# A change to a kernel

A Trainium2 kernel in Tile for eight cores. Each change is traced through the code before it is run; then its result is given, and at the end why.

## The inputs

From the reference program:

~~~python
kernel_name = 'mk_seq_preln_d2_jaxref_r4_616591'
~~~

The reference program's inputs, by name, type and shape, before any split over the cores:

~~~text
L0_attn_x: bfloat16 [4, 512, 1024]
L0_ffn_W_base: bfloat16 [1024, 1024]
L0_ffn_b_base: bfloat16 [1024]
L0_ffn_W_gate: bfloat16 [8, 1024]
L0_ffn_A: bfloat16 [8, 16, 1024]
L0_ffn_B: bfloat16 [8, 1024, 16]
L1_attn_wq_a: bfloat16 [256, 1024]
L1_attn_q_a_ln_w: bfloat16 [256]
L1_attn_wq_b: bfloat16 [4096, 256]
L1_attn_wkv_a: bfloat16 [128, 1024]
L1_attn_kv_a_ln_w: bfloat16 [64]
L1_attn_wkv_b: bfloat16 [6144, 64]
L1_attn_wo: bfloat16 [1024, 4096]
L1_ffn_W: bfloat16 [1024, 1024]
L1_ffn_b: bfloat16 [1024]
L1_ffn_A: bfloat16 [8, 16, 1024]
L1_ffn_B: bfloat16 [8, 1024, 16]
L1_ffn_router_W: bfloat16 [8, 1024]
L1_ffn_router_b: bfloat16 [8]
~~~

## The kernel

This version passes the check below. Parts that the changes do not touch are left out, as marked.

~~~python
import contextlib
import math
import ml_dtypes
import numpy as np
import concourse.bass as bass
from concourse import mybir
BF = mybir.dt.bfloat16
FH = mybir.dt.float16
F32 = mybir.dt.float32
I32 = mybir.dt.int32
ACT = mybir.ActivationFunctionType
ALU = mybir.AluOpType
AX = mybir.AxisListType
C4 = 11
GROUP = [list(range(8))]
SM_SCALE = 128 ** -0.5 * (0.1 * math.log(128.0) + 1.0) ** 2
W8 = ("core_a", "core_b", "hbm")
def input_shard_spec():
    return {
        "L0_ffn_W_base": (W8, None),
        "L0_ffn_W_gate": (None, W8),
        "L0_ffn_A": (None, None, W8),
# ... lines 23 to 33 left out
def _rope_tables():
    dim, base, factor = 64, 10000.0, 128.0
    def corr(r):
        return dim * math.log(2048 / (r * 2 * math.pi)) / (2 * math.log(base))
    low = max(math.floor(corr(32.0)), 0)
    high = min(math.ceil(corr(1.0)), dim - 1)
    hi = high + 0.001 if low == high else float(high)
    ramp = np.clip((np.arange(dim // 2, dtype=np.float32) - low) / (hi - low), 0.0, 1.0)
    keep = 1.0 - ramp
    extra = 1.0 / base ** (np.arange(0, dim, 2, dtype=np.float32) / dim)
    inv = extra / factor * (1.0 - keep) + extra * keep
    fr = np.outer(np.arange(512, dtype=np.float32), inv)
    emb = np.concatenate([fr, fr], -1)
    return np.cos(emb).astype(np.float32), np.sin(emb).astype(np.float32)
def _tables():
# ... lines 49 to 64 left out
    cb = np.concatenate([np.eye(128), pm, selg.reshape(128, 640)], 1).astype(ml_dtypes.bfloat16)
    m64 = np.zeros((128, 4, 16), np.float32)
    par = np.zeros((128, 128), np.float32)
    for i in range(128):
        h, q = i // 16, i % 16
        m64[i, h // 2, q] = 1.0
        par[i, (h % 2) * 64:(h % 2) * 64 + 64] = 1.0
    ch = np.concatenate([np.eye(128), m64.reshape(128, 64), par], 1).astype(np.float16)
    selr = np.zeros((128, 16), np.float32)
    selr[p, p % 16] = 1.0
    pair = np.zeros((128, 128), np.float32)
    pair[p, p % 64] = 0.5
    pair[p, p % 64 + 64] = 0.5
    noti = np.tile(1.0 - np.eye(4).reshape(1, 16), (128, 1))
    i2 = np.zeros((128, 2), np.float32)
    i2[:2] = np.eye(2)
    cf = np.concatenate([selr, pair, noti, i2], 1).astype(np.float32)
    cos, sin = _rope_tables()
    pf = np.zeros((8, 128, 386), np.float32)
    mk = np.zeros((8, 128, 128), np.float32)
    q = p % 16
    for r in range(8):
        pos = np.tile(8 * np.arange(64) + r, 2)
# ... lines 88 to 101 left out
def kernel(tc, ins, outs):
# ... lines 103 to 106 left out
    cb_d, ch_d, cf_d = nc.inline_tensor(cb_np, "tab_cb"), nc.inline_tensor(ch_np, "tab_ch"), nc.inline_tensor(cf_np, "tab_cf")
    pf_d, mk_d = nc.inline_tensor(pf_np, "tab_pf"), nc.inline_tensor(mk_np, "tab_mk")
    V, S, G, T = nc.vector, nc.scalar, nc.gpsimd, nc.tensor
    def bc(ap, shape):
        return ap.to_broadcast(shape)
    with tc.sbuf_pool(name="keep", bufs=1) as kp, tc.psum_pool(name="ps", bufs=2) as ps, \
            tc.sbuf_pool(name="wk", bufs=2) as wk:
        def ps_s():
            return ps.tile([128, 512], F32, name="s", tag="s", bufs=3)
        def ps_a(shape, dt):
            return ps.tile(shape, dt, name="a", tag="a")
        def ps_o(shape, dt=F32):
            return ps.tile(shape, dt, name="o", tag="o", bufs=1)
        def ps_f(shape, dt=F32):
            return ps.tile(shape, dt, name="f", tag="f", bufs=2)
        def c4(dt, cols, name):
            return wk.tile([128, cols], dt, name=name, tag="c4", bufs=C4)
        gr = kp.tile([128, 1024], F32, name="gr")
        w0 = kp.tile([128, 8, 1288], BF, name="w0")
        qa = kp.tile([128, 8, 448], BF, name="qa")
        wq = kp.tile([128, 8, 2, 768], FH, name="wq")
        wov = kp.tile([128, 8, 2, 1024], FH, name="wov")
        w1 = kp.tile([128, 8, 1288], BF, name="w1")
        kall = kp.tile([128, 2, 8, 128], FH, name="kall")
        rall = kp.tile([2, 2, 8, 8], F32, name="rall")
        e16 = kp.tile([128, 8192], BF, name="e16")
        won = e16[:, 0:4096].rearrange("p (b v) -> p b v", b=8)
        woT = e16[:, 4096:8192].rearrange("p (h d) -> p h d", h=4)
        yall = [e16[:].rearrange("p (r d) -> p r d", r=8),
                wq[:].rearrange("p r a f -> p (r a f)")[:, 0:8192].bitcast(BF).rearrange("p (r d) -> p r d", r=8)]
        kp2 = gr[:].bitcast(FH).rearrange("p (t a k) -> p t a k", t=2, a=8)
        oT = w0[:].rearrange("p r f -> p (r f)")[:, 0:4096].bitcast(FH).rearrange("p (t h k) -> p t h k", t=2, h=16)
        cb = kp.tile([128, 960], BF, name="cb")
        ch = kp.tile([128, 320], FH, name="ch")
        cf = kp.tile([128, 162], F32, name="cf")
        pf = kp.tile([128, 386], F32, name="pf")
        mk = kp.tile([128, 128], BF, name="mk")
        x = kp.tile([128, 2, 1024], F32, name="x")
        idb, pmx, selg = cb[:, 0:128], cb[:, 128:320], cb[:, 320:960].rearrange("p (k c) -> p k c", k=10)
        idh, m64, par = ch[:, 0:128], ch[:, 128:192], ch[:, 192:320]
        selr, pairm, noti, id2 = cf[:, 0:16], cf[:, 16:144], cf[:, 144:160], cf[0:2, 160:162]
        cosq, sinq, cosk, sink, mwt = pf[:, 0:128], pf[:, 128:256], pf[:, 256:320], pf[:, 320:384], pf[:, 384:386]
        def rsqrt(dst, src, eps, k):
            q_ = wk.tile([128, 4, 4], F32, name="rsq", bufs=6)
            v, y, a, z = (q_[:, j, 0:k] for j in range(4))
            V.tensor_scalar(v, src, eps, 256.0, op0=ALU.add, op1=ALU.mult)
            V.tensor_scalar(y.bitcast(I32), v.bitcast(I32), -0.5, 1597463007.0, op0=ALU.mult, op1=ALU.add)
            for src_, dst_, cst in ((y, z, 3.0), (z, dst, 12.0)):
                if k == 1:
                    V.scalar_tensor_tensor(a, v, src_, src_, op0=ALU.mult, op1=ALU.mult)
                else:
                    V.tensor_tensor(a, v, src_, op=ALU.mult)
                    V.tensor_tensor(a, a, src_, op=ALU.mult)
                V.scalar_tensor_tensor(dst_, a, cst, src_, op0=ALU.subtract, op1=ALU.mult)
        with tc.collective(replica_groups=GROUP, sems=13,
                           shared_outs=[t[:] for t in (gr, w0, qa, wq, wov, w1, kall, rall, e16)]) as cc:
            sems = list(cc.sems)
            def bcast(k, dst, src, pat):
                inc = cc.remote_dma_broadcast_einops(dst, src, remote_sem=sems[k], repeat=pat)
                cc.wait_inc(sems[k], inc, acquire=[dst])
            xA = c4(BF, 2048, "xA")[:].rearrange("p (n l) -> p n l", n=4)
            xB = c4(BF, 2048, "xB")[:].rearrange("p (t l) -> p t l", t=2)
            xv = ins["L0_attn_x"].rearrange("b (c r) l -> r c b l", r=8)[bass.ds(pid, 1)].rearrange("o c b l -> (o c) b l")
            for lh in range(2):
                nc.sync.dma_start(out=xA[lh * 64:(lh + 1) * 64], in_=xv[:, :, lh * 512:(lh + 1) * 512])
            nc.scalar.dma_start(out=cf[:], in_=cf_d[:, :])
            nc.scalar.dma_start(out=ch[:], in_=ch_d[:, :])
            nc.scalar.dma_start(out=cb[:], in_=cb_d[:, :])
            n0 = c4(BF, 1664, "n0")
            n1 = c4(BF, 1536, "n1")
            n2_ = c4(BF, 2048, "n2")
            W0n, A0n, B0n, qan, kan = n0[:, 0:1024], n0[:, 1024:1152], n0[:, 1152:1280], n0[:, 1280:1536], n0[:, 1536:1664]
            W1n, A1n, B1n, gn = n1[:, 0:1024], n1[:, 1024:1152], n1[:, 1152:1280], n1[0:8, 1280:1536]
# ... lines 180 to 197 left out
            qw16 = kp.tile([128, 2], BF, name="qw16")
            nc.sync.dma_start(out=qw16[:], in_=ins["L1_attn_q_a_ln_w"].rearrange("(b p) -> p b", p=128))
            nc.sync.dma_start(out=won, in_=ins["L1_attn_wo"].rearrange("(b p) v -> p b v", p=128))
            bia = kp.tile([1, 2, 1024], BF, name="bia")
# ... lines 202 to 205 left out
            kw16 = kp.tile([128, 64], BF, name="kw16")
            nc.sync.dma_start(out=kw16[:], in_=ins["L1_attn_kv_a_ln_w"][:].unsqueeze(0).to_broadcast([128, 64]))
            rb16 = kp.tile([2, 8], BF, name="rb16")
            nc.sync.dma_start(out=rb16[:], in_=ins["L1_ffn_router_b"][:].unsqueeze(0).to_broadcast([2, 8]))
            nc.sync.dma_start(out=W1n, in_=ins["L1_ffn_W"][:, :])
            nc.sync.dma_start(out=A1n, in_=ins["L1_ffn_A"].rearrange("e r d -> (e r) d"))
            nc.sync.dma_start(out=B1n.rearrange("p (e r) -> p e r", e=8), in_=ins["L1_ffn_B"].rearrange("e o r -> o e r"))
            ones = kp.tile([1, 128], BF, name="ones")
            G.memset(ones[:], 1.0)
            lhz = wk.tile([128, 512], BF, name="lhz", tag="pp", bufs=4)
            V.memset(lhz[:], 0.0)
            pz = ps_f([128, 512])
            for _ in range(20):
                T.matmul(pz[:], lhz[:, 0:128], lhz[:], start=True, stop=True, skip_group_check=True)
            warm = kp.tile([1, 1], F32, name="warm")
            G.memset(warm[:], 0.0)
            S.activation(warm[:], warm[:], ACT.Exp)
            early = contextlib.ExitStack()
            early.enter_context(tc.manual_schedule(engines={mybir.EngineType.PE, mybir.EngineType.Pool}))
            st = wk.tile([128, 4, 6], F32, name="st", bufs=1)
            mv = wk.tile([128, 4, 2], F32, name="mv", bufs=1)
            for n in range(4):
                V.bn_stats(st[:, n], xA[:, n])
                V.bn_aggr(mv[:, n], st[:, n])
            me = wk.tile([128, 4, 2], F32, name="me", bufs=1)
            V.tensor_copy(me[:, :, 0], mv[:, :, 0])
            V.tensor_tensor(me[:, :, 1], mv[:, :, 0], mv[:, :, 0], op=ALU.mult)
            V.tensor_tensor(me[:, :, 1], me[:, :, 1], mv[:, :, 1], op=ALU.add)
            pst = ps_o([128, 8])
            T.matmul(pst[:], pairm, me[:].rearrange("p n k -> p (n k)"), start=True, stop=True)
            mr = wk.tile([128, 4, 2], F32, name="mr", bufs=1)
            V.tensor_copy(mr[:], pst[:].rearrange("p (n k) -> p n k", k=2))
            m2 = wk.tile([128, 4], F32, name="m2", bufs=1)
            V.tensor_tensor(m2[:], mr[:, :, 0], mr[:, :, 0], op=ALU.mult)
            V.tensor_tensor(m2[:], mr[:, :, 1], m2[:], op=ALU.subtract)
            rsqrt(mr[:, :, 1], m2[:], 1e-5, 4)
            hA = c4(FH, 2048, "hA")[:].rearrange("p (n l) -> p n l", n=4)
            psg = ps_o([64, 512])
            k = 0
            for n in range(3, -1, -1):
                w = 4 - n
                V.tensor_scalar(hA[:, n], xA[:, n], mr[:, n, 0:1], mr[:, n, 1:2], op0=ALU.subtract, op1=ALU.mult)
                prod = c4(FH, 2048, "prod")[:].rearrange("p (j l) -> p j l", j=4)
                V.tensor_tensor(prod[:, 0:w], bc(hA[:, n:n + 1], [128, w, 512]), hA[:, n:4], op=ALU.mult)
                base = sum(4 - j for j in range(n))
                for j in range(w):
                    T.matmul(psg[:], selg[:, base + j], prod[:, j], start=(k == 0), stop=(k == 9))
                    k += 1
            gs = c4(F32, 1024, "gs")
            S.copy(gs[0:16, 0:512], psg[0:16])
            V.tensor_copy(gs[0:16, 512:1024], psg[32:48])
            bcast(0, gr[:], gs[0:16, :], "R p f -> S (R p) f")
            hT = c4(FH, 2048, "hT")[:].rearrange("p (a j n c) -> p a j n c", a=2, j=4, n=4)
            for j in range(4):
                pt = ps_a([128, 4, 2, 64], FH)
                for n in range(4):
                    T.transpose(pt[:, n].rearrange("p a c -> p (a c)"), hA[:, n, j * 128:(j + 1) * 128], idh)
                S.copy(hT[:, :, j].rearrange("p a n c -> p n a c"), pt[:])
            s1 = c4(BF, 1288, "s1")
# ... lines 265 to 270 left out
            T.transpose(pt[:, 128:256], A0n, idb)
            T.transpose(pt[:, 256:264], gn[:, 0], idb[0:8, 0:8])
            T.transpose(pt[:, 264:272], gn[:, 1], idb[0:8, 0:8])
            V.tensor_copy(s1[:, 1024:1288], pt[:, 0:264])
            bcast(1, w0[:], s1[:, 0:1288], "R p f -> S p R f")
            s5 = c4(BF, 1288, "s5")
            V.tensor_copy(s5[:, 1280:1288], pt[:, 264:272])
            s2 = wk.tile([128, 448], BF, name="s2", tag="pp", bufs=4)
            pt = ps_a([128, 1024], BF)
            for b in range(2):
                T.transpose(pt[:, b * 128:(b + 1) * 128], qan[:, b], idb)
            S.copy(s2[:, 0:256], pt[:, 0:256])
            pk = ps_a([128, 192], F32)
            T.matmul(pk[:], kan, pmx, start=True, stop=True)
            V.tensor_copy(s2[:, 256:448], pk[:])
            bcast(2, qa[:], s2[:], "R p f -> S p R f")
            qw = kp.tile([128, 2], F32, name="qw")
# ... lines 288 to 291 left out
            for lb in range(2):
                pq, pr_ = ps_s(), ps_f([128, 256])
                for h in range(4):
                    lw = qbn[:, h, lb * 128:(lb + 1) * 128]
                    T.matmul(pq[:, h * 128:(h + 1) * 128], lw, qrhs[:, h, 0:128], start=True, stop=True)
                    T.matmul(pr_[:, h * 64:64 + h * 64], lw, qrhs[:, h, 128:192], start=True, stop=True)
                S.activation(s3[:, lb, 0:512], pq[:], ACT.Copy, scale=qw[:, lb:lb + 1])
                V.tensor_scalar(s3[:, lb, 512:768], pr_[:], qw[:, lb:lb + 1], None, op0=ALU.mult)
            bcast(3, wq[:], s3, "R p a f -> S p R a f")
            s4_ = []
            def prep_wov(pr):
                if pr == 0:
                    s4_.append(c4(FH, 2048, "s4")[:].rearrange("p (a f) -> p a f", a=2))
                s4 = s4_[0]
                for hh in range(2):
                    h = pr * 2 + hh
                    pt = ps_a([128, 1024], BF)
                    for b in range(8):
                        T.transpose(pt[:, b * 128:(b + 1) * 128], won[:, b, h * 128:(h + 1) * 128], idb)
                    (V.tensor_copy if h % 2 else S.copy)(woT[:, h], pt[:])
                for half in range(2):
                    po = ps_f([128, 512])
                    for hh in range(2):
                        T.matmul(po[hh * 64:(hh + 1) * 64, :], wvn[:, pr * 2 + hh],
                                 woT[:, pr * 2 + hh, half * 512:(half + 1) * 512], start=True, stop=True)
                    S.copy(s4[:, pr, half * 512:(half + 1) * 512], po[:])
            def prep_w1():
                pt = ps_a([128, 1024], BF)
                for b in range(8):
                    T.transpose(pt[:, b * 128:(b + 1) * 128], W1n[:, b * 128:(b + 1) * 128], idb)
                S.copy(s5[:, 0:1024], pt[:])
                pt = ps_a([128, 1024], BF)
                T.transpose(pt[:, 0:128], B1n, idb)
                T.transpose(pt[:, 128:256], A1n, idb)
                V.tensor_copy(s5[:, 1024:1280], pt[:, 0:256])
# ... lines 327 to 330 left out
            mx = wk.tile([128, 8, 4], F32, name="mx", bufs=1)
            V.tensor_reduce(mx[:], gv, axis=AX.X, op=ALU.max)
            e = wk.tile([128, 2, 8, 16], F32, name="e", bufs=1)
            em = lambda k: e[:, k].rearrange("p b (m n) -> p b m n", m=4)
            en = lambda k: e[:, k].rearrange("p b (m n) -> p b n m", m=4)
            V.tensor_tensor(em(0), pg[:].rearrange("p b (m n) -> p b m n", m=4), bc(mx[:].unsqueeze(2), [128, 8, 4, 4]), op=ALU.subtract)
            S.activation(e[:, 0], e[:, 0], ACT.Exp, scale=1.0 / math.sqrt(512.0))
            se = wk.tile([128, 8, 4], F32, name="se", bufs=1)
            V.tensor_reduce(se[:], en(0), axis=AX.X, op=ALU.add)
            V.reciprocal(se[:], se[:])
            V.tensor_tensor(em(1), em(0), bc(se[:].unsqueeze(2), [128, 8, 4, 4]), op=ALU.mult)
            V.tensor_scalar(e[:, 1, :, 0:16:5], e[:, 1, :, 0:16:5], 1.0, None, op0=ALU.add)
            P2 = wk.tile([128, 8, 16, 2], FH, name="P2", bufs=1)
            for d in range(2):
                V.tensor_copy(P2[:, :, :, d], e[:, 1])
            hTv = hT.rearrange("p a j n c -> p (a j) n c")
            st0 = [wk.tile([128, 2, 6], F32, name="lnst", bufs=4) for _ in range(2)]
            for b2 in range(2):
                pm_ = [ps_s(), ps_s()]
                for t in range(2):
                    T.matmul(pm_[t][:], idb, xB[:, t, b2 * 512:(b2 + 1) * 512], start=True, stop=False, skip_group_check=True)
                for bb in range(4):
                    b = b2 * 4 + bb
                    tmp = wk.tile([128, 1024], FH, name="tmp", tag="pp", bufs=4)
                    (G if b in (2, 5) else V).tensor_tensor(tmp[:].rearrange("p (m n c d) -> p (m n) c d", m=4, n=4, d=2).rearrange("p (m n) c d -> p m n (c d)", m=4).rearrange("p m n (c d) -> p m n c d", d=2),
                                    bc(P2[:, b].rearrange("p (m n) d -> p m n d", m=4).unsqueeze(3), [128, 4, 4, 32, 2]),
                                    bc(hTv[:, b].unsqueeze(2), [128, 4, 4, 64]).rearrange("p m n (c d) -> p m n c d", d=2), op=ALU.mult)
                    tv = tmp[:].rearrange("p (m t k) -> p m t k", m=4, t=2)
                    for t in range(2):
                        for m in range(4):
                            T.matmul(pm_[t][:, bb * 128:(bb + 1) * 128], tv[:, m, t], idh, start=False, stop=(m == 3), skip_group_check=True)
                for t in range(2):
                    V.bn_stats(st0[t][:, b2], pm_[t][:])
                    S.copy(x[:, t, b2 * 512:(b2 + 1) * 512], pm_[t][:])
            def layer_norm_T(t, s_=None, fill=None):
                lt = c4(FH, 2048, "lnh")
                h_, hT_ = lt[:, 0:1024], lt[:, 1024:2048].rearrange("p (b k) -> p b k", b=8)
                if s_ is None:
                    s_ = wk.tile([128, 2, 6], F32, name="lnst", bufs=4)
                    for k_ in range(2):
                        V.bn_stats(s_[:, k_], x[:, t, k_ * 512:(k_ + 1) * 512])
                mv_ = wk.tile([128, 4], F32, name="lnmv", bufs=4)
                V.bn_aggr(mv_[:, 0:2], s_[:])
                rsqrt(mv_[:, 2:3], mv_[:, 1:2], 1e-5, 1)
                V.scalar_tensor_tensor(mv_[:, 3:4], mv_[:, 0:1], -1.0, mv_[:, 2:3], op0=ALU.mult, op1=ALU.mult)
                S.activation(h_[:, 512:1024], x[:, t, 512:1024], ACT.Identity, scale=mv_[:, 2:3], bias=mv_[:, 3:4])
                V.tensor_scalar(h_[:, 0:512], x[:, t, 0:512], mv_[:, 0:1], mv_[:, 2:3], op0=ALU.subtract, op1=ALU.mult)
                if fill is not None:
                    fill()
                pt_ = ps_a([128, 8, 128], FH)
                for b_ in range(8):
                    T.transpose(pt_[:, b_], h_[:, b_ * 128:(b_ + 1) * 128], idh)
                V.tensor_copy(hT_[:, 0:4], pt_[:, 0:4])
                S.copy(hT_[:, 4:8], pt_[:, 4:8])
                return hT_
            def ffn0(t, h1):
                pl = ps_a([128, 136], F32)
                for b in range(8):
                    T.matmul(pl[:], h1[:, b], w0[:, b, 1152:1288], start=(b == 0), stop=(b == 7))
                lg = wk.tile([128, 4, 8], F32, name="lg", bufs=4)
                lg0, m8, ge, rw = (lg[:, j] for j in range(4))
                V.tensor_copy(lg0, pl[:, 128:136])
                V.max(m8, lg0)
                V.tensor_scalar(ge, lg0, m8[:, 1:2], None, op0=ALU.is_ge)
                V.tensor_scalar(lg0, lg0, m8[:, 0:1], None, op0=ALU.subtract)
                S.activation(lg0, lg0, ACT.Exp)
                V.tensor_tensor(rw, lg0, ge, op=ALU.mult)
                sm = wk.tile([128, 1], F32, name="sm", bufs=4)
                V.tensor_reduce(sm[:], rw, axis=AX.X, op=ALU.add)
                V.reciprocal(sm[:], sm[:])
                V.tensor_scalar(rw, rw, sm[:], None, op0=ALU.mult)
                tw = wk.tile([128, 2, 128], FH, name="tw")
                V.tensor_tensor(tw[:, 0].rearrange("p (e r) -> p e r", e=8), pl[:, 0:128].rearrange("p (e r) -> p e r", e=8),
                                bc(rw.unsqueeze(2), [128, 8, 16]), op=ALU.mult)
                pf_ = [ps_s(), ps_s()]
                for half in range(2):
                    o_ = pf_[half][:]
                    for b in range(8):
                        T.matmul(o_, h1[:, b], w0[:, half * 4:half * 4 + 4, b * 128:(b + 1) * 128], start=(b == 0), stop=False)
                    T.matmul(o_, ones[:], bia[:, 0, half * 512:(half + 1) * 512], start=False, stop=False)
                pt = ps_a([128, 128], FH)
                T.transpose(pt[:], tw[:, 0], idh)
                S.copy(tw[:, 1], pt[:])
                for half in range(2):
                    T.matmul(pf_[half][:], tw[:, 1], w0[:, half * 4:half * 4 + 4, 1024:1152], start=False, stop=True)
                for half in range(2):
                    hs = slice(half * 512, (half + 1) * 512)
                    V.tensor_tensor(x[:, t, hs], pf_[half][:], x[:, t, hs], op=ALU.add)
            def latents(t, h2):
                pl = ps_f([128, 448])
                for b in range(8):
                    T.matmul(pl[:], h2[:, b], qa[:, b], start=(b == 0), stop=(b == 7))
                ss = wk.tile([128, 4], F32, name="ss")
                sj = wk.tile([128, 256], FH, name="sj", bufs=1)
                S.activation(sj[:, 0:64], pl[:, 256:320], ACT.Square, scale=1.0 / 8, accum_out=ss[:, 0:1])
                S.activation(sj[:], pl[:, 0:256], ACT.Square, scale=1.0 / 16, accum_out=ss[:, 1:2])
                k1 = wk.tile([128, 2, 64], F32, name="k1", bufs=1)
                V.tensor_tensor(k1[:, 0], pl[:, 320:384], cosk, op=ALU.mult)
                V.tensor_tensor(k1[:, 1], pl[:, 384:448], sink, op=ALU.mult)
                nat = wk.tile([128, 384], FH, name="nat", bufs=1)
                V.tensor_tensor(nat[:, 64:128], k1[:, 0], k1[:, 1], op=ALU.add)
                rsqrt(ss[:, 2:4], ss[:, 0:2], 1e-6, 2)
                V.scalar_tensor_tensor(nat[:, 0:64], pl[:, 256:320], ss[:, 2:3], kw16[:], op0=ALU.mult, op1=ALU.mult)
                S.activation(nat[:, 128:384], pl[:, 0:256], ACT.Copy, scale=ss[:, 3:4])
                lat = wk.tile([128, 3, 128], FH, name="lat")
                pt = ps_a([128, 3, 128], FH)
                for j in range(3):
                    T.transpose(pt[:, j], nat[:, j * 128:(j + 1) * 128], idh)
                V.tensor_copy(lat[:, 0], pt[:, 0])
                bcast(6 + t, kall[:, t], lat[:, 0], "R p f -> S p R f")
                S.copy(lat[:, 1:3], pt[:, 1:3])
                return lat[:, 1:3]
            def queries(t, hg, ql):
                qt = c4(FH, 2048, "qt")
                q = qt[:, 0:1024].rearrange("p (a h q) -> p h a q", a=8, h=8)
# ... lines 446 to 449 left out
                def main_pe(rr):
                    pq = hold[rr] = ps_f([128, 512])
                    for h in range(4):
                        for lb in range(2):
                            T.matmul(pq[:, h * 128:(h + 1) * 128], wq[:, hg * 2 + rr, lb, h * 128:(h + 1) * 128], ql[:, lb], start=(lb == 0), stop=(lb == 1))
                def main_v(rr):
                    V.tensor_tensor(q[:, rr * 4:rr * 4 + 4], v(hold[rr][:], 4), b4(cosq, 4), op=ALU.mult)
                def rot_pe():
                    pq = hold[2] = ps_f([128, 512])
                    for k in range(4):
                        for lb in range(2):
                            T.matmul(pq[:, k * 128:(k + 1) * 128], wq[:, hg * 2 + k // 2, lb, 512 + k % 2 * 128:640 + k % 2 * 128], ql[:, lb], start=(lb == 0), stop=(lb == 1))
                def rot_v():
                    V.tensor_tensor(v(t2, 4), v(hold[2][:], 4), b4(sinq, 4), op=ALU.mult)
                def add(rr):
                    for k in range(2):
                        dst = q[64:128, rr * 4 + k:rr * 4 + 4:2]
                        (G if k else V).tensor_tensor(dst, dst, v(t2[k * 64:(k + 1) * 64, rr * 256:(rr + 1) * 256], 2), op=ALU.add)
                chunks = [[lambda: rot_pe()],
                          [lambda: main_pe(0), lambda: rot_v()],
                          [lambda: main_pe(1), lambda: main_v(0), lambda: add(0)],
                          [lambda: main_v(1), lambda: add(1)]]
                return qt[:, 0:1024].rearrange("p (a k) -> p a k", a=8), chunks
            def values(t):
                ve = c4(FH, 1536, "veo")[:].rearrange("p (a f) -> p a f", a=8)
                G.memset(ve[:, :, 0:64], 0.0)
                G.memset(ve[:, :, 128:192], 0.0)
                V.tensor_copy(kp2[:, t].rearrange("p a (r c) -> p a r c", r=8), kall[:, t].rearrange("p r (a c) -> p a r c", a=8))
                pv_ = ps_a([128, 8, 64], FH)
                for a in range(8):
                    T.transpose(pv_[:, a], kp2[0:64, t, a], idh[0:64, 0:64])
                V.tensor_copy(ve[:, :, 64:128], pv_[:])
                return ve
            class Unit:
                pass
            blocks = [(t, hg) for t in range(2) for hg in range(4)]
            units = []
            for t, hg in blocks:
                for i in range(4):
                    for n in range(2):
                        u = Unit()
                        u.t, u.hg, u.i, u.n, u.w, u.k = t, hg, i, n, 128 * (i + 1), len(units)
                        units.append(u)
            Q, VE, PO, RS = {}, {}, {}, {}
            def st_S(u):
                u.s = ps_s()
                T.matmul(u.s[:, 0:u.w], Q[u.t, u.hg][:, u.n * 4 + u.i], kp2[:, u.t, u.n * 4:u.n * 4 + u.i + 1].rearrange("p a k -> p (a k)"),
                         start=True, stop=False, skip_group_check=True)
                T.matmul(u.s[:, u.w - 128:u.w], idb, mk[:], start=False, stop=True, skip_group_check=True)
            def st_M(u):
                u.mn = wk.tile([128, 1], F32, name="mn", bufs=4)
                V.tensor_reduce(u.mn[:], u.s[:, 0:u.w], axis=AX.X, op=ALU.min)
            def st_E(u):
                if u.i == 0 and u.n == 0:
                    RS[u.t, u.hg] = wk.tile([128, 2, 4], F32, name="rs", bufs=3)
                u.pp = wk.tile([128, 2, 512], FH, name="pp", tag="pp", bufs=4)
                S.activation(u.pp[:, 0, 0:u.w], u.s[:, 0:u.w], ACT.Exp, scale=-1.0, bias=u.mn[:], accum_out=RS[u.t, u.hg][:, u.n, u.i:u.i + 1])
            def st_X(u):
                u.pt = ps_a([128, 4, 128], FH)
                for j in range(u.i + 1):
                    T.transpose(u.pt[:, j], u.pp[:, 0, j * 128:(j + 1) * 128], idh)
            def st_C(u):
                (V.tensor_copy if u.k % 4 == 3 else S.copy)(u.pp[:, 1, 0:u.w], u.pt[:, 0:u.i + 1].rearrange("p j k -> p (j k)"))
            def st_O(u):
                if u.i == 0 and u.n == 0:
                    PO[u.t, u.hg] = ps_o([128, 2, 4, 4, 16])
                po = PO[u.t, u.hg]
                pe = u.pp[:, 1].rearrange("p (j h e q) -> p j e h q", j=4, e=2, q=16)
                for j in range(u.i + 1):
                    T.matmul(po[:, u.n, u.i], VE[u.t][:, u.n * 4 + j, 64:192], pe[:, j, 0], start=(j == 0), stop=False, skip_group_check=True)
                    T.matmul(po[:, u.n, u.i], VE[u.t][:, u.n * 4 + j, 0:128], pe[:, j, 1], start=False, stop=(j == u.i), skip_group_check=True)
            def finish(t, hg):
                rs, hold = RS[t, hg], {}
                def a():
                    nb = hold["nb"] = c4(FH, 2048, "nb")
                    V.reciprocal(rs[:], rs[:])
                    G.tensor_tensor(nb[:, 0:512].rearrange("p (a k) -> p a k", a=8), bc(m64.unsqueeze(1), [128, 8, 64]),
                                    bc(rs[:].rearrange("p n i -> p (n i)").unsqueeze(2), [128, 8, 64]), op=ALU.mult)
                    S.copy(nb[:, 1024:2048].bitcast(F32), PO[t, hg][:].rearrange("p n i h q -> p (n i h q)"))
                def b():
                    pn = hold["pn"] = ps_a([128, 512], F32)
                    T.matmul(pn[:], par, hold["nb"][:, 0:512], start=True, stop=True)
                def c():
                    V.tensor_tensor(oT[:, t, hg * 4:hg * 4 + 4].rearrange("p h (a q) -> p a h q", a=8),
                                    hold["nb"][:, 1024:2048].bitcast(F32).rearrange("p (a h q) -> p a h q", a=8, h=4),
                                    hold["pn"][:].rearrange("p (a h q) -> p a h q", a=8, h=4), op=ALU.mult)
                return a, b, c
            def project(t, p0, p1):
                for half in range(2):
                    hs = slice(half * 512, (half + 1) * 512)
                    pw = ps_f([128, 512])
                    for g in range(p0, p1, 4):
                        for pr in range(g, g + 4):
                            T.matmul(pw[:], oT[:, t, pr], wov[:, pr // 2, pr % 2, hs], start=(pr == p0), stop=(pr == p1 - 1))
                        yield
                    V.tensor_tensor(x[:, t, hs], pw[:], x[:, t, hs], op=ALU.add)
                    yield
            def ffn1(t):
                lt = c4(FH, 2048, "lnh")
                h_, h3 = lt[:, 0:1024], lt[:, 1024:2048].rearrange("p (b k) -> p b k", b=8)
                s_ = wk.tile([128, 2, 6], F32, name="lnst", bufs=4)
                for k_ in range(2):
                    V.bn_stats(s_[:, k_], x[:, t, k_ * 512:(k_ + 1) * 512])
                mv_ = wk.tile([128, 4], F32, name="lnmv", bufs=4)
# ... lines 554 to 572 left out
                lg3 = wk.tile([128, 8], F32, name="lg3")
# ... lines 574 to 576 left out
                rsd = wk.tile([2, 8], F32, name="rsd")
# ... lines 578 to 583 left out
                tS = wk.tile([128, 128], F32, name="tS", bufs=1)
# ... lines 585 to 595 left out
                rl = wk.tile([2, 10], F32, name="rl")
# ... lines 597 to 603 left out
                rx = wk.tile([2, 8, 16], F32, name="rx")
# ... lines 605 to 608 left out
                rwt = wk.tile([128, 2], F32, name="rwt")
                V.tensor_copy(rwt[:], prw[:])
                tT = wk.tile([128, 2, 64], FH, name="tT")
# ... lines 612 to 620 left out
            def store(t, y):
# ... lines 622 to 625 left out
                else:
                    for half in range(2):
                        hs = slice(half * 512, (half + 1) * 512)
                        bcast(11 + half, yall[1][:, :, hs], y[:, hs], "R p f -> S p R f")
                    for half in range(2):
                        hs = slice(half * 512, (half + 1) * 512)
                        for n in range(2):
                            nc.sync.dma_start(out=ov[1, n, :, :, hs], in_=yall[1][n * 64:(n + 1) * 64, :, hs])
            h10 = layer_norm_T(0, st0[0], lambda: prep_wov(0))
            h11 = layer_norm_T(1, st0[1])
            ffn0(0, h10)
            ffn0(1, h11)
            ql = [latents(0, layer_norm_T(0, fill=lambda: prep_wov(1)))]
            ql.append(latents(1, layer_norm_T(1, fill=prep_w1)))
            early.close()
            bcast(4, wov[:], s4_[0], "R p a f -> S p R a f")
            bcast(5, w1[:], s5[:, 0:1288], "R p f -> S p R f")
            ET = mybir.EngineType
            with tc.manual_schedule(engines={ET.Pool}):
# ... lines 645 to 650 left out
                for b, (t, hg) in enumerate(blocks[1:]):
                    nxt, ch_ = None, None
                    def start(t=t, hg=hg, b=b):
                        Q[t, hg], ch2 = queries(t, hg, ql[t])
                        for j, c_ in enumerate(ch2):
                            work[b * 8 + 2 + j] += c_
                    work[b * 8 + 1].append(start)
                work[20].append(lambda: VE.__setitem__(1, values(1)))
                def chain():
                    yield from project(0, 0, 16)
                    yield from ffn1(0)
# ... lines 662 to 689 left out
~~~

## The check

Each version is built for the chip and then run in the instruction-level simulator with its race detector on. The run must end, and the outputs must be finite and agree with the reference within bounds. A version can fail by a data race, a semaphore race, a deadlock, NaN or inf, wrong values, a read of memory that it has not written, or a refusal by the build. The simulator fills memory that was never written with NaN and refuses most reads of bytes that still belong to an earlier tile. Tile gives a tile its slot at its first write; tiles of one tag take their slots in the order in which the code first writes them, while other ready work may be reordered; a deadlock over slots is found when the kernel is built. The race detector takes semaphore waits and drains, with what follows from them, as order. Queue order serves between TensorE's matmuls and transposes, except in the row-tile case below; on another engine it does not order a compute instruction's write after an earlier compute instruction's read, whatever the distance. It also counts as data races, when nothing orders them, two engines on one PSUM bank and 32-partition quadrant, reads included; two matmuls from different row tiles of one tiling mode into one bank and quadrant; and two Pool instructions in which different Q7 cores both read or both write the same 16 partitions, the cores being counted from each operand's start partition. A wait on an engine's compute instruction covers its earlier compute instructions. Most reads of SBUF or PSUM bytes last written under another tensor's name are refused, padding included.

## Change 1, to the kernel above

~~~diff
--- before.py
+++ after.py
@@ -69,16 +69,15 @@
         h, q = i // 16, i % 16
         m64[i, h // 2, q] = 1.0
         par[i, (h % 2) * 64:(h % 2) * 64 + 64] = 1.0
-    ch = np.concatenate([np.eye(128), m64.reshape(128, 64), par], 1).astype(np.float16)
     selr = np.zeros((128, 16), np.float32)
     selr[p, p % 16] = 1.0
+    ch = np.concatenate([np.eye(128), m64.reshape(128, 64), par, selr], 1).astype(np.float16)
     pair = np.zeros((128, 128), np.float32)
     pair[p, p % 64] = 0.5
     pair[p, p % 64 + 64] = 0.5
-    noti = np.tile(1.0 - np.eye(4).reshape(1, 16), (128, 1))
     i2 = np.zeros((128, 2), np.float32)
     i2[:2] = np.eye(2)
-    cf = np.concatenate([selr, pair, noti, i2], 1).astype(np.float32)
+    cf = np.concatenate([pair, i2], 1).astype(np.float32)
     cos, sin = _rope_tables()
     pf = np.zeros((8, 128, 386), np.float32)
     mk = np.zeros((8, 128, 128), np.float32)
@@ -121,7 +120,7 @@
             return ps.tile(shape, dt, name="f", tag="f", bufs=2)
         def c4(dt, cols, name):
             return wk.tile([128, cols], dt, name=name, tag="c4", bufs=C4)
-        gr = kp.tile([128, 1024], F32, name="gr")
+        gr = kp.tile([128, 1024], FH, name="gr")
         w0 = kp.tile([128, 8, 1288], BF, name="w0")
         qa = kp.tile([128, 8, 448], BF, name="qa")
         wq = kp.tile([128, 8, 2, 768], FH, name="wq")
@@ -134,17 +133,17 @@
         woT = e16[:, 4096:8192].rearrange("p (h d) -> p h d", h=4)
         yall = [e16[:].rearrange("p (r d) -> p r d", r=8),
                 wq[:].rearrange("p r a f -> p (r a f)")[:, 0:8192].bitcast(BF).rearrange("p (r d) -> p r d", r=8)]
-        kp2 = gr[:].bitcast(FH).rearrange("p (t a k) -> p t a k", t=2, a=8)
+        kp2 = [gr[:].rearrange("p (a k) -> p a k", a=8), w0[:].rearrange("p r f -> p (r f)")[:, 4096:5120].bitcast(FH).rearrange("p (a k) -> p a k", a=8)]
         oT = w0[:].rearrange("p r f -> p (r f)")[:, 0:4096].bitcast(FH).rearrange("p (t h k) -> p t h k", t=2, h=16)
         cb = kp.tile([128, 960], BF, name="cb")
-        ch = kp.tile([128, 320], FH, name="ch")
-        cf = kp.tile([128, 162], F32, name="cf")
+        ch = kp.tile([128, 336], FH, name="ch")
+        cf = kp.tile([128, 130], F32, name="cf")
         pf = kp.tile([128, 386], F32, name="pf")
         mk = kp.tile([128, 128], BF, name="mk")
         x = kp.tile([128, 2, 1024], F32, name="x")
         idb, pmx, selg = cb[:, 0:128], cb[:, 128:320], cb[:, 320:960].rearrange("p (k c) -> p k c", k=10)
         idh, m64, par = ch[:, 0:128], ch[:, 128:192], ch[:, 192:320]
-        selr, pairm, noti, id2 = cf[:, 0:16], cf[:, 16:144], cf[:, 144:160], cf[0:2, 160:162]
+        selr, pairm, id2 = ch[:, 320:336], cf[:, 0:128], cf[0:2, 128:130]
         cosq, sinq, cosk, sink, mwt = pf[:, 0:128], pf[:, 128:256], pf[:, 256:320], pf[:, 320:384], pf[:, 384:386]
         def rsqrt(dst, src, eps, k):
             q_ = wk.tile([128, 4, 4], F32, name="rsq", bufs=6)
@@ -170,8 +169,8 @@
             for lh in range(2):
                 nc.sync.dma_start(out=xA[lh * 64:(lh + 1) * 64], in_=xv[:, :, lh * 512:(lh + 1) * 512])
             nc.scalar.dma_start(out=cf[:], in_=cf_d[:, :])
-            nc.scalar.dma_start(out=ch[:], in_=ch_d[:, :])
-            nc.scalar.dma_start(out=cb[:], in_=cb_d[:, :])
+            nc.sync.dma_start(out=cb[:], in_=cb_d[:, :])
+            nc.sync.dma_start(out=ch[:], in_=ch_d[:, :])
             n0 = c4(BF, 1664, "n0")
             n1 = c4(BF, 1536, "n1")
             n2_ = c4(BF, 2048, "n2")
@@ -212,11 +211,13 @@
             nc.sync.dma_start(out=B1n.rearrange("p (e r) -> p e r", e=8), in_=ins["L1_ffn_B"].rearrange("e o r -> o e r"))
             ones = kp.tile([1, 128], BF, name="ones")
             G.memset(ones[:], 1.0)
-            lhz = wk.tile([128, 512], BF, name="lhz", tag="pp", bufs=4)
-            V.memset(lhz[:], 0.0)
-            pz = ps_f([128, 512])
-            for _ in range(20):
-                T.matmul(pz[:], lhz[:, 0:128], lhz[:], start=True, stop=True, skip_group_check=True)
+            lhz = kall[:].rearrange("p t r k -> p (t r k)")[:, 0:512]
+            V.memset(lhz, 0.0)
+            def keep_warm(n):
+                pz = ps_f([128, 512])
+                for _ in range(n):
+                    T.matmul(pz[:], lhz[:, 0:128], lhz, start=True, stop=True, skip_group_check=True)
+            keep_warm(22)
             warm = kp.tile([1, 1], F32, name="warm")
             G.memset(warm[:], 0.0)
             S.activation(warm[:], warm[:], ACT.Exp)
@@ -224,13 +225,16 @@
             early.enter_context(tc.manual_schedule(engines={mybir.EngineType.PE, mybir.EngineType.Pool}))
             st = wk.tile([128, 4, 6], F32, name="st", bufs=1)
             mv = wk.tile([128, 4, 2], F32, name="mv", bufs=1)
-            for n in range(4):
+            me = wk.tile([128, 4, 2], F32, name="me", bufs=1)
+            jk = wk.tile([128, 512], FH, name="jk", tag="pp", bufs=4)
+            S.activation(jk[:], xA[:, 3], ACT.Identity, scale=1.0 / 512, accum_out=me[:, 3, 0:1])
+            S.activation(jk[:], xA[:, 3], ACT.Square, scale=512.0 ** -0.5, accum_out=me[:, 3, 1:2])
+            for n in range(3):
                 V.bn_stats(st[:, n], xA[:, n])
                 V.bn_aggr(mv[:, n], st[:, n])
-            me = wk.tile([128, 4, 2], F32, name="me", bufs=1)
-            V.tensor_copy(me[:, :, 0], mv[:, :, 0])
-            V.tensor_tensor(me[:, :, 1], mv[:, :, 0], mv[:, :, 0], op=ALU.mult)
-            V.tensor_tensor(me[:, :, 1], me[:, :, 1], mv[:, :, 1], op=ALU.add)
+            V.tensor_copy(me[:, 0:3, 0], mv[:, 0:3, 0])
+            V.tensor_tensor(me[:, 0:3, 1], mv[:, 0:3, 0], mv[:, 0:3, 0], op=ALU.mult)
+            V.tensor_tensor(me[:, 0:3, 1], me[:, 0:3, 1], mv[:, 0:3, 1], op=ALU.add)
             pst = ps_o([128, 8])
             T.matmul(pst[:], pairm, me[:].rearrange("p n k -> p (n k)"), start=True, stop=True)
             mr = wk.tile([128, 4, 2], F32, name="mr", bufs=1)
@@ -239,21 +243,25 @@
             V.tensor_tensor(m2[:], mr[:, :, 0], mr[:, :, 0], op=ALU.mult)
             V.tensor_tensor(m2[:], mr[:, :, 1], m2[:], op=ALU.subtract)
             rsqrt(mr[:, :, 1], m2[:], 1e-5, 4)
+            V.scalar_tensor_tensor(m2[:], mr[:, :, 0], -1.0, mr[:, :, 1], op0=ALU.mult, op1=ALU.mult)
             hA = c4(FH, 2048, "hA")[:].rearrange("p (n l) -> p n l", n=4)
             psg = ps_o([64, 512])
             k = 0
             for n in range(3, -1, -1):
                 w = 4 - n
-                V.tensor_scalar(hA[:, n], xA[:, n], mr[:, n, 0:1], mr[:, n, 1:2], op0=ALU.subtract, op1=ALU.mult)
+                if n < 2:
+                    S.activation(hA[:, n], xA[:, n], ACT.Identity, scale=mr[:, n, 1:2], bias=m2[:, n:n + 1])
+                else:
+                    V.tensor_scalar(hA[:, n], xA[:, n], mr[:, n, 0:1], mr[:, n, 1:2], op0=ALU.subtract, op1=ALU.mult)
                 prod = c4(FH, 2048, "prod")[:].rearrange("p (j l) -> p j l", j=4)
                 V.tensor_tensor(prod[:, 0:w], bc(hA[:, n:n + 1], [128, w, 512]), hA[:, n:4], op=ALU.mult)
                 base = sum(4 - j for j in range(n))
                 for j in range(w):
                     T.matmul(psg[:], selg[:, base + j], prod[:, j], start=(k == 0), stop=(k == 9))
                     k += 1
-            gs = c4(F32, 1024, "gs")
-            S.copy(gs[0:16, 0:512], psg[0:16])
-            V.tensor_copy(gs[0:16, 512:1024], psg[32:48])
+            gs = wk.tile([128, 1024], FH, name="gs", tag="pp", bufs=4)
+            S.activation(gs[0:16, 0:512], psg[0:16], ACT.Copy, scale=512.0 ** -0.5)
+            V.tensor_scalar(gs[0:16, 512:1024], psg[32:48], 512.0 ** -0.5, None, op0=ALU.mult)
             bcast(0, gr[:], gs[0:16, :], "R p f -> S (R p) f")
             hT = c4(FH, 2048, "hT")[:].rearrange("p (a j n c) -> p a j n c", a=2, j=4, n=4)
             for j in range(4):
@@ -275,7 +283,7 @@
             bcast(1, w0[:], s1[:, 0:1288], "R p f -> S p R f")
             s5 = c4(BF, 1288, "s5")
             V.tensor_copy(s5[:, 1280:1288], pt[:, 264:272])
-            s2 = wk.tile([128, 448], BF, name="s2", tag="pp", bufs=4)
+            s2 = c4(BF, 448, "s2")
             pt = ps_a([128, 1024], BF)
             for b in range(2):
                 T.transpose(pt[:, b * 128:(b + 1) * 128], qan[:, b], idb)
@@ -299,22 +307,20 @@
                 V.tensor_scalar(s3[:, lb, 512:768], pr_[:], qw[:, lb:lb + 1], None, op0=ALU.mult)
             bcast(3, wq[:], s3, "R p a f -> S p R a f")
             s4_ = []
-            def prep_wov(pr):
+            def prep_wov_t(h):
+                pt = ps_a([128, 1024], BF)
+                for b in range(8):
+                    T.transpose(pt[:, b * 128:(b + 1) * 128], won[:, b, h * 128:(h + 1) * 128], idb)
+                S.copy(woT[:, h], pt[:])
+            def prep_wov_m(pr):
                 if pr == 0:
                     s4_.append(c4(FH, 2048, "s4")[:].rearrange("p (a f) -> p a f", a=2))
-                s4 = s4_[0]
-                for hh in range(2):
-                    h = pr * 2 + hh
-                    pt = ps_a([128, 1024], BF)
-                    for b in range(8):
-                        T.transpose(pt[:, b * 128:(b + 1) * 128], won[:, b, h * 128:(h + 1) * 128], idb)
-                    (V.tensor_copy if h % 2 else S.copy)(woT[:, h], pt[:])
                 for half in range(2):
                     po = ps_f([128, 512])
                     for hh in range(2):
                         T.matmul(po[hh * 64:(hh + 1) * 64, :], wvn[:, pr * 2 + hh],
                                  woT[:, pr * 2 + hh, half * 512:(half + 1) * 512], start=True, stop=True)
-                    S.copy(s4[:, pr, half * 512:(half + 1) * 512], po[:])
+                    S.copy(s4_[0][:, pr, half * 512:(half + 1) * 512], po[:])
             def prep_w1():
                 pt = ps_a([128, 1024], BF)
                 for b in range(8):
@@ -334,7 +340,7 @@
             em = lambda k: e[:, k].rearrange("p b (m n) -> p b m n", m=4)
             en = lambda k: e[:, k].rearrange("p b (m n) -> p b n m", m=4)
             V.tensor_tensor(em(0), pg[:].rearrange("p b (m n) -> p b m n", m=4), bc(mx[:].unsqueeze(2), [128, 8, 4, 4]), op=ALU.subtract)
-            S.activation(e[:, 0], e[:, 0], ACT.Exp, scale=1.0 / math.sqrt(512.0))
+            S.activation(e[:, 0], e[:, 0], ACT.Exp, )
             se = wk.tile([128, 8, 4], F32, name="se", bufs=1)
             V.tensor_reduce(se[:], en(0), axis=AX.X, op=ALU.add)
             V.reciprocal(se[:], se[:])
@@ -343,6 +349,8 @@
             P2 = wk.tile([128, 8, 16, 2], FH, name="P2", bufs=1)
             for d in range(2):
                 V.tensor_copy(P2[:, :, :, d], e[:, 1])
+            prep_wov_t(0)
+            prep_wov_t(1)
             hTv = hT.rearrange("p a j n c -> p (a j) n c")
             st0 = [wk.tile([128, 2, 6], F32, name="lnst", bufs=4) for _ in range(2)]
             for b2 in range(2):
@@ -352,7 +360,7 @@
                 for bb in range(4):
                     b = b2 * 4 + bb
                     tmp = wk.tile([128, 1024], FH, name="tmp", tag="pp", bufs=4)
-                    (G if b in (2, 5) else V).tensor_tensor(tmp[:].rearrange("p (m n c d) -> p (m n) c d", m=4, n=4, d=2).rearrange("p (m n) c d -> p m n (c d)", m=4).rearrange("p m n (c d) -> p m n c d", d=2),
+                    (G if b in (2, 6) else V).tensor_tensor(tmp[:].rearrange("p (m n c d) -> p (m n) c d", m=4, n=4, d=2).rearrange("p (m n) c d -> p m n (c d)", m=4).rearrange("p m n (c d) -> p m n c d", d=2),
                                     bc(P2[:, b].rearrange("p (m n) d -> p m n d", m=4).unsqueeze(3), [128, 4, 4, 32, 2]),
                                     bc(hTv[:, b].unsqueeze(2), [128, 4, 4, 64]).rearrange("p m n (c d) -> p m n c d", d=2), op=ALU.mult)
                     tv = tmp[:].rearrange("p (m t k) -> p m t k", m=4, t=2)
@@ -362,9 +370,9 @@
                 for t in range(2):
                     V.bn_stats(st0[t][:, b2], pm_[t][:])
                     S.copy(x[:, t, b2 * 512:(b2 + 1) * 512], pm_[t][:])
-            def layer_norm_T(t, s_=None, fill=None):
+            def layer_norm_a(t, s_=None):
                 lt = c4(FH, 2048, "lnh")
-                h_, hT_ = lt[:, 0:1024], lt[:, 1024:2048].rearrange("p (b k) -> p b k", b=8)
+                h_ = lt[:, 0:1024]
                 if s_ is None:
                     s_ = wk.tile([128, 2, 6], F32, name="lnst", bufs=4)
                     for k_ in range(2):
@@ -375,15 +383,17 @@
                 V.scalar_tensor_tensor(mv_[:, 3:4], mv_[:, 0:1], -1.0, mv_[:, 2:3], op0=ALU.mult, op1=ALU.mult)
                 S.activation(h_[:, 512:1024], x[:, t, 512:1024], ACT.Identity, scale=mv_[:, 2:3], bias=mv_[:, 3:4])
                 V.tensor_scalar(h_[:, 0:512], x[:, t, 0:512], mv_[:, 0:1], mv_[:, 2:3], op0=ALU.subtract, op1=ALU.mult)
-                if fill is not None:
-                    fill()
+                return lt
+            def layer_norm_b(lt):
+                h_, hT_ = lt[:, 0:1024], lt[:, 1024:2048].rearrange("p (b k) -> p b k", b=8)
                 pt_ = ps_a([128, 8, 128], FH)
                 for b_ in range(8):
                     T.transpose(pt_[:, b_], h_[:, b_ * 128:(b_ + 1) * 128], idh)
                 V.tensor_copy(hT_[:, 0:4], pt_[:, 0:4])
                 S.copy(hT_[:, 4:8], pt_[:, 4:8])
                 return hT_
-            def ffn0(t, h1):
+            st_ = {}
+            def ffn0_gate(t, h1):
                 pl = ps_a([128, 136], F32)
                 for b in range(8):
                     T.matmul(pl[:], h1[:, b], w0[:, b, 1152:1288], start=(b == 0), stop=(b == 7))
@@ -402,12 +412,17 @@
                 tw = wk.tile([128, 2, 128], FH, name="tw")
                 V.tensor_tensor(tw[:, 0].rearrange("p (e r) -> p e r", e=8), pl[:, 0:128].rearrange("p (e r) -> p e r", e=8),
                                 bc(rw.unsqueeze(2), [128, 8, 16]), op=ALU.mult)
-                pf_ = [ps_s(), ps_s()]
+                st_[t] = [tw]
+            def ffn0_main(t, h1):
+                pf_ = [ps_s(), ps_s()] if t == 0 else [ps_s(), ps_f([128, 512])]
                 for half in range(2):
                     o_ = pf_[half][:]
+                    T.matmul(o_, ones[:], bia[:, 0, half * 512:(half + 1) * 512], start=True, stop=False)
                     for b in range(8):
-                        T.matmul(o_, h1[:, b], w0[:, half * 4:half * 4 + 4, b * 128:(b + 1) * 128], start=(b == 0), stop=False)
-                    T.matmul(o_, ones[:], bia[:, 0, half * 512:(half + 1) * 512], start=False, stop=False)
+                        T.matmul(o_, h1[:, b], w0[:, half * 4:half * 4 + 4, b * 128:(b + 1) * 128], start=False, stop=False)
+                st_[t].append(pf_)
+            def ffn0_lora(t):
+                tw, pf_ = st_[t]
                 pt = ps_a([128, 128], FH)
                 T.transpose(pt[:], tw[:, 0], idh)
                 S.copy(tw[:, 1], pt[:])
@@ -416,7 +431,7 @@
                 for half in range(2):
                     hs = slice(half * 512, (half + 1) * 512)
                     V.tensor_tensor(x[:, t, hs], pf_[half][:], x[:, t, hs], op=ALU.add)
-            def latents(t, h2):
+            def lat_a(t, h2):
                 pl = ps_f([128, 448])
                 for b in range(8):
                     T.matmul(pl[:], h2[:, b], qa[:, b], start=(b == 0), stop=(b == 7))
@@ -432,6 +447,9 @@
                 rsqrt(ss[:, 2:4], ss[:, 0:2], 1e-6, 2)
                 V.scalar_tensor_tensor(nat[:, 0:64], pl[:, 256:320], ss[:, 2:3], kw16[:], op0=ALU.mult, op1=ALU.mult)
                 S.activation(nat[:, 128:384], pl[:, 0:256], ACT.Copy, scale=ss[:, 3:4])
+                st_[2 + t] = nat
+            def lat_b(t):
+                nat = st_[2 + t]
                 lat = wk.tile([128, 3, 128], FH, name="lat")
                 pt = ps_a([128, 3, 128], FH)
                 for j in range(3):
@@ -474,10 +492,10 @@
                 ve = c4(FH, 1536, "veo")[:].rearrange("p (a f) -> p a f", a=8)
                 G.memset(ve[:, :, 0:64], 0.0)
                 G.memset(ve[:, :, 128:192], 0.0)
-                V.tensor_copy(kp2[:, t].rearrange("p a (r c) -> p a r c", r=8), kall[:, t].rearrange("p r (a c) -> p a r c", a=8))
+                V.tensor_copy(kp2[t].rearrange("p a (r c) -> p a r c", r=8), kall[:, t].rearrange("p r (a c) -> p a r c", a=8))
                 pv_ = ps_a([128, 8, 64], FH)
                 for a in range(8):
-                    T.transpose(pv_[:, a], kp2[0:64, t, a], idh[0:64, 0:64])
+                    T.transpose(pv_[:, a], kp2[t][0:64, a], idh[0:64, 0:64])
                 V.tensor_copy(ve[:, :, 64:128], pv_[:])
                 return ve
             class Unit:
@@ -493,7 +511,7 @@
             Q, VE, PO, RS = {}, {}, {}, {}
             def st_S(u):
                 u.s = ps_s()
-                T.matmul(u.s[:, 0:u.w], Q[u.t, u.hg][:, u.n * 4 + u.i], kp2[:, u.t, u.n * 4:u.n * 4 + u.i + 1].rearrange("p a k -> p (a k)"),
+                T.matmul(u.s[:, 0:u.w], Q[u.t, u.hg][:, u.n * 4 + u.i], kp2[u.t][:, u.n * 4:u.n * 4 + u.i + 1].rearrange("p a k -> p (a k)"),
                          start=True, stop=False, skip_group_check=True)
                 T.matmul(u.s[:, u.w - 128:u.w], idb, mk[:], start=False, stop=True, skip_group_check=True)
             def st_M(u):
@@ -631,12 +649,29 @@
                         hs = slice(half * 512, (half + 1) * 512)
                         for n in range(2):
                             nc.sync.dma_start(out=ov[1, n, :, :, hs], in_=yall[1][n * 64:(n + 1) * 64, :, hs])
-            h10 = layer_norm_T(0, st0[0], lambda: prep_wov(0))
-            h11 = layer_norm_T(1, st0[1])
-            ffn0(0, h10)
-            ffn0(1, h11)
-            ql = [latents(0, layer_norm_T(0, fill=lambda: prep_wov(1)))]
-            ql.append(latents(1, layer_norm_T(1, fill=prep_w1)))
+            keep_warm(8)
+            h1a = layer_norm_a(0, st0[0])
+            h1b = layer_norm_a(1, st0[1])
+            h10 = layer_norm_b(h1a)
+            ffn0_gate(0, h10)
+            ffn0_main(0, h10)
+            h11 = layer_norm_b(h1b)
+            ffn0_lora(0)
+            h2a = layer_norm_a(0)
+            ffn0_gate(1, h11)
+            ffn0_main(1, h11)
+            h20 = layer_norm_b(h2a)
+            ffn0_lora(1)
+            h2b = layer_norm_a(1)
+            lat_a(0, h20)
+            prep_wov_t(2)
+            prep_wov_t(3)
+            prep_wov_m(0)
+            ql = [lat_b(0)]
+            prep_wov_m(1)
+            lat_a(1, layer_norm_b(h2b))
+            prep_w1()
+            ql.append(lat_b(1))
             early.close()
             bcast(4, wov[:], s4_[0], "R p a f -> S p R a f")
             bcast(5, w1[:], s5[:, 0:1288], "R p f -> S p R f")
~~~

### Trace

1. The hunks in order.
 - Tables: `selr` moves from `cf` (F32) to `ch` (fp16, 336 columns). `noti` goes, and `cf` shrinks to 130 columns.
 - `gr` becomes fp16 [128,1024]. `kp2` becomes a list: `gr` for t=0, `w0` flat columns 4096:5120 for t=1.
 - The loads of `cb` and `ch` move to the sync queue.
 - `lhz` becomes a view of `kall` (first 512 columns). `keep_warm(n)` runs 22 matmuls, and 8 more later.
 - Statistics of block 3 go to ScalarE through `jk` (tag pp). `hA[0]` and `hA[1]` are made on ScalarE with bias `m2`.
 - `gs` becomes fp16, tag pp, scaled by 512**-0.5, and the Exp loses its scale. `s2` moves to tag c4.
 - `prep_wov`, `layer_norm_T`, `ffn0` and `latents` are split and interleaved. The bias matmul moves to the front. `ffn0_main(1)` uses one s and one f bank. Pool takes b 2 and 6.

2. Tables. `ch` has 128+64+128+16 = 336 columns, and `selr = ch[:, 320:336]`. `cf` has 128+2 = 130, with `pairm` at 0:128 and `id2` at 128:130. `selr` is defined before the concatenation. The uses of `selr` (and any use of `noti`) stand in left-out lines. `selr` and `gr` are both fp16 now, so a matmul of the two has matching dtypes.

3. `kp2`. For t=0, `gr` gives 8x128 fp16 columns. Are old readers of `gr` finished when `values(0)` writes it? They are local reads of one tile, which Tile orders. For t=1, columns 4096:5120 of `w0` are beside `oT`, which ends at 4096 (2x16x128 = 4096), so there is no overlap. `w0` was last read by `ffn0_lora(1)`. Remote writes to `w0` come once, by bcast 1, and `ffn0` acquires them. No fault.

4. Statistics. Block 3: Identity with scale 1/512 accumulates the mean, Square with 512**-0.5 accumulates E[x^2]. `me[:, 0:3, ...]` and `me[:, 3, ...]` together fill all 8 columns before the `pairm` matmul. `jk` is written twice by ScalarE within one tile; its contents are not read. For n<2: `x*rstd + m2` with `m2 = -mean*rstd`, which equals the subtract form. `m2` is rewritten only after the variance was used by `rsqrt`. Values hold.

5. Gram path. `gs[0:16, 0:1024]` is written in two halves from `psg[0:16]` and `psg[32:48]`, both fp16 to SBUF, and the broadcast of 8x16 rows fills `gr`'s 128 partitions. The scale equals the old `1.0 / math.sqrt(512.0)`, applied before a linear sum and max subtraction. A full sum of 512 normalised squares is about 512, or about 23 after scaling, well within fp16 range; rounding near 0.01 in an exponent is small. Values hold.

6. Slots of tag pp (4): `jk`, `gs`, then `tmp` eight times, then `pp`. Each earlier tile has a last access that does not depend on a later one. Tag c4 (11): `s2` replaces `gs`; `s4` is now first written after four `lnh` tiles. By then the four `prod`, `xA`, `hA`, `xB`, `hT` and `s1` have their last readers earlier in PE order. The printed lines show no cycle; some c4 users are in left-out lines.

7. PSUM. Banks: s 3 + a 2 + o 1 + f 2 = 8. `ffn0_main(0)` holds two s banks until `ffn0_lora(0)`, which is issued before `ffn0_main(1)` takes s and f. `lat_a(0)`'s f bank is released when `nat` is done, and that needs nothing from `prep_wov_m`. The bias matmul with `start=True` covers all 128 output partitions and 512 columns, so the bits are set for the later adds. `lat_b(0)` reads `nat` (bufs=1) before `lat_a(1)` writes it. These close.

8. `lhz = kall[:].rearrange("p t r k -> p (t r k)")[:, 0:512]`. In numbers, `kall` is [2,8,128] per partition, so the view is t=0, r=0..3: the slots that ranks 0 to 3 fill by `bcast(6 + t, kall[:, t], lat[:, 0], ...)`. The memset writes all 512 columns, so the matmuls read written data under the tensor's own name. The remaining question is what keeps a peer's write of `kall[:, 0]` away from these accesses.

9. Take the memset and the first 22 matmuls. A peer sends bcast 6 only after `lat_a(0)`, which needs `qa` from every core, `w0` and `gr`. This core's send of `gr` waits on the DVE write of `gs`, later than the memset on DVE, and on `psg` matmuls through that write. The 22 matmuls are earlier on PE, and a wait on an engine's compute instruction covers its earlier compute instructions. So these accesses are ordered before any peer's `kall` write.

10. Now `keep_warm(8)`, called just before `h1a = layer_norm_a(0, st0[0])`. On PE it stands in code order after the matmuls that make `s1`, `s2`, `s3` and after the mixing matmuls. What does this core send after it and before a peer's bcast 6? Bcasts 0 to 3 all have sources made by PE work before `keep_warm(8)`. The next printed sends are bcast 6 itself, in `lat_b(0)`, and later 7, 4 and 5.

11. So trace core 0 slow and core 1 fast. Core 1 receives 0, 1, 2 (and 3) from all cores, runs softmax, mixing, `ffn0`, `lat_a(0)`, `lat_b(0)`, and broadcasts its latents into `kall[:, 0, 1]` on core 0, which is columns 128:256 of `lhz`. Core 0 has sent its 0 to 3 but may still be before, or inside, its 8 matmuls that read `lhz`. No semaphore carries "core 0's keep_warm(8) is finished" to core 1.

12. Does local dependency tracking close it? Core 0's own bcast 6 names `kall[:, 0]` as destination, so core 0's send may wait for core 0's matmuls. That orders core 0's DMA, not core 1's. `wait_inc(..., acquire=[dst])` orders later readers after arrival; it cannot hold an arrival back. Could the collective's own handshake do it? `shared_outs` lists `kall` once on entry, and the memset and both `keep_warm` calls come after entry. A ready signal renewed at each broadcast would order it, but no printed line shows one, and the Trainium skill does not say.

13. Compare the other reused shared buffers. `e16` is read as `woT` to make `s4`, whose bcast 4 follows those reads and tells the peers. `w0` and `gr` get no second remote write. `lhz` in `kall` is the one local reader with no later message before the remote write.

14. Weighing: layout, values, slots and PSUM close. The open place is the read of `kall` by the second `keep_warm` against peers' bcast 6. It produces no wrong number, since `pz` is not read, but it is two accesses to the same SBUF bytes without order, on any schedule as seen by semaphores. The forecast is a data race; the doubt is whether the collective renews its ready signals per broadcast.

Verdict before the run: it fails with a data race (chance of passing: 36 in 100).

### Result

The version failed with a data race.

~~~text
concourse.bass_interp.WorkerRaceCondition: Worker process crashed during simulation: 1 (exit code 1), 2 (exit code 1), 3 (exit code 1), 4 (exit code 1), 5 (exit code 1), 6 (exit code 1), 7 (exit code 1), 8 (exit code 1)
Worker 1 raised bass_rust.RaceCondition: Multi-core race on kall_116: prior op issued by core 0, current op issued by core 3 (detected on core 0)
WRITE(kall_116) without proper synchronization with prior op READ(kall_116) which is core 0 PE instruction #359, but this WRITE is only synchronized with core 0 PE instructions through #127.
Prior Instruction I-495 :  PE Matmult out=[dt.float32@f_487_set:[[512, 128], [1, 512]]] in=[dt.float16@kall_116_set:[[2048, 128], [1, 512]], dt.float16@kall_116_set:[[2048, 128], [1, 128]]] start_tensor_calc=True stop_tensor_calc=True tile_size=(128, 128) tile_position=(0, 0) ldweights=False  layer=timed_kernel
Current Instruction I-749 :  PL RemoteDMABroadcastHostgenTriggerAnt wait:S[DVE_88]>=131 out=[dt.float16@kall_116_set:[[2048, 128], [1, 1024]]] in=[dt.float16@lat_743_set:[[384, 128], [1, 128]]] contiguous_bytes=256 remote_sem=107 remote_sem_name=collective_6_88 local_sem_update=SyncUpdate(sync_type='semaphore', id=127, ant_name='DMAHOSTGEN1_88', update_mode='sem-add-imm', update_value=16, update_reg=None) src_stride_d=0 src_stride_i=262144 src_stride_j=0 dst_stride_s=256 dst_stride_i=262144 dst_stride_j=0 dim_i=128 dim_j=1 dst_shared=False cce=0 cce_dtype=0 replica_group_size=8 port_peer_only= [cut]
Prior Instruction Traceback:
File "kernel.py", line 652, in kernel
keep_warm(8)
File "kernel.py", line 219, in keep_warm
T.matmul(pz[:], lhz[:, 0:128], lhz, start=True, stop=True, skip_group_check=True)
Current Instruction Traceback:
File "kernel.py", line 670, in kernel
q
~~~

## Trying a fix

Step 11 found this fault. Core 0's PE #359, I-495 from `keep_warm(8)`, reads `kall`; core 3's I-749, with `remote_sem_name=collective_6_88`, writes it, ordered only after core 0's PE #127. A warm-up operand outside every remotely written buffer removes the pair and keeps both calls.

~~~diff
--- before.py
+++ after.py
@@ -212,5 +212,5 @@
             ones = kp.tile([1, 128], BF, name="ones")
             G.memset(ones[:], 1.0)
-            lhz = kall[:].rearrange("p t r k -> p (t r k)")[:, 0:512]
+            lhz = kp.tile([128, 512], FH, name="lhz")[:]
             V.memset(lhz, 0.0)
             def keep_warm(n):
~~~

No peer names a private `lhz`, so peers' writes of `kall` meet no warm-up access, and the matmuls keep their shapes, dtype and PSUM slots. The new tile costs 1024 bytes per partition, while `gr` shrank by 2048, so space should hold. What remains is a fault that the race hid: rounding in the fp16 Gram path, or an order in the interleaved layers. Both looked sound in the trace. Chance of passing: 86 in 100.

The patched version passed the check.

The run confirms that the private `lhz` closes the race on `kall` and fits; it was not run on a chip. The patch cures the fault and adds no order for it. It gives up the change's reuse of `kall`, at 1024 bytes per partition. Since step 9 found the first 22 matmuls ordered, a private operand for `keep_warm(8)` alone is another place to mend.

## Why change 1 failed

The deciding rule, from the message, is that a remote write must be synchronized with the receiver's earlier reads. By default `wait_inc` executes nothing: it makes this core's later accesses to the buffers in `acquire=` wait for the count, so it cannot hold back the arrivals it counts. Before the change `lhz` was a private `wk` tile, which no peer writes.

On a chip only the checker objects: the racing access is a read feeding `pz`, which no printed line reads, and the latents still land intact.

The trace in hindsight. The forecast was right, for the right cause. Step 10 decided it, by asking what core 0 sends between `keep_warm(8)` and a peer's bcast 6; step 11 gave the interleaving.

The failing run settles step 12's doubt: no "ready signal renewed at each broadcast" ordered this pair. Step 9's order rests on the printed lines; the patched version moves the first 22 matmuls off `kall` too, so its pass does not test that step.

Step 13 calls `lhz` "the one local reader with no later message before the remote write". The printed lines do not establish this: `yall[1]` lies over `wq`, which bcasts 11 and 12 rewrite, and the step never tests it. What orders that lies at least partly in left-out lines; the patched version shows no fault there. Steps 2 and 6 also leaned on left-out lines. Step 6 places all the last readers "earlier in PE order", but the printed last readers of `xA` and `hT` are on ScalarE, VectorE or Pool, and that of `s1` is bcast 1; nothing in the result turned on it.

To carry over. When scratch reads are moved onto a buffer that peers will broadcast into, check that each such read is ordered before every peer's write of the same bytes. One such order is a send that follows the finished read and that the writing peer waits for, directly or through another core. Reads whose results are discarded still count for the detector.
